# Batched cross-attention over long contexts with keys and queries split into bf16

A Trainium2 kernel in raw Bass, and a series of changes to it. Each change is traced through the code, then its result is given.

The kernel takes eight batches through a four-stage pipeline: `steps` calls `step(prep, rate, att, fin)`, and a `Fori` of two trips carries the middle batches. Within a step each compute engine walks slots of the 52 attention units, and `PREP_SLOT` and `RATE_SLOT` place the projection pieces, which pass through PSUM banks `M0` and `M1`. The tensor engine writes scores to three banks in turn, the scalar engine takes their Exp into `pr`, the vector engine reduces and forms residuals, and Pool splits keys and queries into bf16 parts. The sync engine stores those parts to DRAM and loads them back stacked in `ka` and `qa`. Semaphores order the engines: most thresholds are the batch number times the increments per batch plus an index, and `wait` emits nothing for a value of zero or less.

## The inputs

The reference program's inputs, by name, type and shape:

~~~text
x: float32 [8, 256, 160]
ctx_768: float32 [8, 1601, 96]
L0_xattn_w_q: float32 [160, 160]
L0_xattn_w_k: float32 [160, 96]
L0_xattn_w_v: float32 [160, 96]
L0_xattn_w_k_dis: float32 [160, 96]
L0_xattn_w_v_dis: float32 [160, 96]
L0_xattn_w_gate: float32 [1, 96]
L0_xattn_b_gate: float32 [1]
L0_xattn_anat_gate_logit: float32 []
L0_xattn_dis_gate_logit: float32 []
L0_xattn_w_out: float32 [160, 160]
L0_xattn_b_out: float32 [160]
L1_xattn_Wq: float32 [160, 160]
L1_xattn_Wk: float32 [96, 160]
L1_xattn_Wv: float32 [96, 160]
L1_xattn_Wq_ca: float32 [4, 160]
L1_xattn_Wk_ca: float32 [96, 160]
L1_xattn_Wv_ca: float32 [96, 160]
L1_xattn_Wout: float32 [160, 160]
L1_xattn_b_out: float32 [160]
~~~

## The kernel

This version passes the check below. Parts that the changes do not touch are left out, as marked.

~~~python
import numpy as np
import concourse.bass as bass
from concourse import mybir
from contextlib import ExitStack
B, S, D, C, NKEY, NCA = 8, 256, 160, 96, 1597, 4
NCTX = NKEY + NCA
P = 128
QT = S // P
H0, D0, T0 = 20, 8, 16
HA = P // D0
HB = H0 - HA
H1, D1 = 8, 20
G, HG = 2, 4
PAD = 32
KT = -(-NKEY // P)
LAST = NKEY - (KT - 1) * P
CH = 400
NCH = 4
KW = CH * NCH
NC2 = 96
CT = H1 * NC2 // P
HALF = 2
UNITS = G * KT * (HG // HALF)
ST = 3
NP = 4
PARTS_K = (0, 0, 0, 1, 1, 2)
PARTS_Q = (0, 1, 2, 0, 1, 0)
TERMS = len(PARTS_K)
KR = TERMS * D1
SPLIT_A = 6 * D1
SPLIT_B = D - SPLIT_A
W128 = dict(ident=128, spread=128, mask_a=HA, mask_b=HB, mask_h=HG, mask_v=64, mask_v4=32, b0p=G,
            b1n=D, logits=3, wq0=G * D, wo0a=G * P, wo0b=G * P, wq1=G * 2 * SPLIT_A,
            wqpp=G * G * P, wo1=G * D, mask_v2=G * P)
W96 = dict(wk0=D, wkd0=D, wv0=D, wvd0=D, wg=1, repeat=S, wk1=SPLIT_A + 64, wv1=D, wkca=G * P,
           wvca=G * P, wqca=G * P)
def offsets(table):
    at, out = 0, {}
    for name, n in table.items():
        out[name] = (at, at + n)
        at += n
    return out, at
O128, N128 = offsets(W128)
O96, N96 = offsets(W96)
PREP_SLOT = {0: "small", 2: "q0", 4: "s0", 6: "s1", 8: "s2", 10: "k0", 12: "k1", 14: "k2",
             16: "t0", 18: "t1", 20: "t2", 22: "z", 25: "h", 28: "q1", 30: "k3", 32: "kb0",
             34: "kb1", 37: "hn"}
PREP = [PREP_SLOT[n] for n in sorted(PREP_SLOT)]
RATE_SLOT = {2: "ca", 4: "caq", 8: "v0", 10: "cs0", 12: "cs1", 16: "cs2", 18: "v1", 20: "v2",
             24: "ct0", 26: "ct1", 28: "m0", 30: "ct2", 32: "c1", 34: "v3", 36: "c2", 40: "v4",
             42: "sc", 46: "pe", 48: "zc", 51: "m1"}
RATE = [RATE_SLOT[n] for n in sorted(RATE_SLOT)]
DEN1, OUT, DEN0 = 6, 14, 38
MAX_SLOTS = 47
NRATE, NPREP = len(RATE), len(PREP)
KEYS = ["k0", "k1", "k2", "k3", "kb0", "kb1"]
NMAX = H1 * QT * NCH
PREP_LINKS = 9
RATE_LINKS = 9
KSTORES = 7
class Batch:
    def __init__(self, i, c):
        self.i, self.c, self.par = i, c, c % 2
    @property
    def n(self):
        return 2 * self.i + self.c
    @property
    def half(self):
        return self.i + self.c // 2
def wait(eng, sem, value):
    if not (isinstance(value, int) and value <= 0):
        eng.wait_ge(sem, value)
def steps(eng, step):
    one = lambda c: Batch(0, c)
    step(one(0), None, None, None)
    step(one(1), one(0), None, None)
    step(one(2), one(1), one(0), None)
    with eng.Fori(0, 2) as i:
        for c in (1, 2):
            step(Batch(i, c + 2), Batch(i, c + 1), Batch(i, c), Batch(i, c - 1))
    step(one(7), one(6), one(5), one(4))
    step(None, one(7), one(6), one(5))
    step(None, None, one(7), one(6))
    step(None, None, None, one(7))
def program(nc, x_t, ctx_t, ca_n, w128, w96, out):
    fp32, bf16 = mybir.dt.float32, mybir.dt.bfloat16
    ALU, ACT, AX = mybir.AluOpType, mybir.ActivationFunctionType, mybir.AxisListType
# ... lines 88 to 90 left out
    with ctx:
        def sb(name, shape, dt=fp32):
            return ctx.enter_context(nc.sbuf_tensor(name, shape, dt))
        def sem(name):
            return ctx.enter_context(nc.semaphore(name))
        wp = sb("wp", [P, N128])
        wc = sb("wc", [C, N96])
        def W(name, rows=P):
            return wp[0:rows, O128[name][0]:O128[name][1]]
        def Wc(name, rows=C):
            return wc[0:rows, O96[name][0]:O96[name][1]]
        cT = [sb(f"cT{p}", [C, NCTX]) for p in range(2)]
# ... lines 103 to 111 left out
        vb4 = sb("vb4", [P, 32])
        q0a = sb("q0a", [P, S])
        q0b = sb("q0b", [HB * D0, S])
        e0 = sb("e0", [P, QT, 2 * H0 * T0])
        m0x = sb("m0x", [P, QT, 2 * H0])
        d0 = sb("d0", [P, QT, 2 * H0])
        pT0 = sb("pT0", [P, 5, S])
        z0a = sb("z0a", [P, S])
        z0b = sb("z0b", [HB * D0, S])
        hT = [sb(f"hT{p}", [P, G, S]) for p in range(2)]
        hn = [sb(f"hn{p}", [P, QT, G * P]) for p in range(2)]
        res = [sb(f"res{p}", [P, QT, D]) for p in range(2)]
        qs = e0[0:SPLIT_A, 0, 0:2 * S]
        qsp = sb("qsp", [SPLIT_A, 3, 2 * S], bf16)
        kr = sb("kr", [P, 2, CH])
        qr = sb("qr", [SPLIT_A, 2 * S])
        kspa = sb("kspa", [SPLIT_A, 3, KW], bf16)
        kspb = sb("kspb", [P, 3, 2, CH], bf16)
        ka = [sb(f"ka{p}", [KR + 3, H1, KW], bf16) for p in range(2)]
        qa = [sb(f"qa{p}", [KR + 3, H1, S], bf16) for p in range(2)]
        mx = sb("mx", [P, H1 * QT, NCH])
        nm = sb("nm", [P, H1 * QT])
        mr = sb("mr", [HG * QT, P])
        msp = sb("msp", [HG * QT, 3, P], bf16)
        v = [sb(f"v{p}", [P, KT, H1, PAD]) for p in range(2)]
        pr = sb("pr", [P, NP, HALF * S])
        k2b = sb("k2b", [P, G, HG, NCA])
        v2b = sb("v2b", [H1 * NCA, G * P])
        caq = sb("caq", [P, G, NC2])
        caqb = sb("caqb", [P, G, HG, NC2])
        cm = sb("cm", [P, CT])
# ... lines 143 to 150 left out
        p2e = sb("p2e", [H1 * NCA, S])
        zc = [sb(f"zc{p}", [P, G, S]) for p in range(2)]
        us = sb("us", [P, G, S])
        rb = sb("rb", [P, G, S])
        o1 = rb[:, :, :].rearrange("p g s -> p (g s)")[:, 0:QT * D]
        bank = [ctx.enter_context(nc.psum_tensor(f"bank{n}", [P, 512], fp32)) for n in range(8)]
        U, SX, M0, M1 = bank[3], bank[4:6], bank[6], bank[7]
        kscr = nc.dram_tensor("kscr", (2, 3, D, KW), bf16).ap()
        qscr = nc.dram_tensor("qscr", (2, 3, D, S), bf16).ap()
        mscr = nc.dram_tensor("mscr", (G, 3, HG * QT, P), bf16).ap()
        w_loaded = sem("w_loaded")
        in_loaded = [sem(f"in_loaded{p}") for p in range(2)]
        ones_loaded = sem("ones_loaded")
        consts = sem("consts")
        m0_full, m0_read = sem("m0_full"), sem("m0_read")
        m1_full, m1_read = sem("m1_full"), sem("m1_read")
        fin_full, fin_read = sem("fin_full"), sem("fin_read")
        sev_ready = sem("sev_ready")
        gz_ready, gz_exp = sem("gz_ready"), sem("gz_exp")
        prep_chain = sem("prep_chain")
        rate_chain = sem("rate_chain")
        split_chain = sem("split_chain")
        query_chain = sem("query_chain")
        z_chain = sem("z_chain")
        e0_exp, w0_ready, p0_ready = sem("e0_exp"), sem("w0_ready"), sem("p0_ready")
        tok0_ready, tok2_ready = sem("tok0_ready"), sem("tok2_ready")
        k1_ready = sem("k1_ready")
        ksp_ready, qsp_ready = sem("ksp_ready"), sem("qsp_ready")
        kscr_done, qscr_done = sem("kscr_done"), sem("qscr_done")
        kq_loaded = [[sem(f"kq_loaded{p}{g}") for g in range(G)] for p in range(2)]
        sx_full, sx_read = sem("sx_full"), sem("sx_read")
        msp_ready = sem("msp_ready")
        mscr_done = sem("mscr_done")
        m_loaded = [sem(f"m_loaded{g}") for g in range(G)]
        st_full, exp_done, pv_done = sem("st_full"), sem("exp_done"), sem("pv_done")
        caqb_ready, cm_ready = sem("caqb_ready"), sem("cm_ready")
        cden_ready, pc_ready = sem("cden_ready"), sem("pc_ready")
        s2_exp, p2_ready = sem("s2_exp"), sem("p2_ready")
# ... lines 189 to 194 left out
        def chunks_of(k):
            return [(n // (QT * NCH), n // NCH % QT, n % NCH, n)
                    for n in range(NMAX) if n * MAX_SLOTS // NMAX == k]
        def unit(k):
            return k // (KT * 2), k // 2 % KT, k % 2
        def st_bank(b, k):
            return bank[(k + b.par) % ST]
        def last_use(b, k):
            if k >= ST:
                return k - ST
            return next(n for n in (-1, -2, -3) if (UNITS + n + 1 - b.par) % ST == (k + b.par) % ST)
        def on_its_own(eng):
            eng.sem_inc(passed, 1)
        block = ctx.enter_context(nc.Block())
        @block.sync
        def _(sp):
            def load_inputs(b):
                p = b.par
                sp.dma_start(cT[p][:, :], ctx_t[bass.ds(b.n, 1)].rearrange("a c n -> (a c) n"))\
                  .then_inc(in_loaded[p], 16)
                sp.dma_start(hT[p][:, :, :], x_t[bass.ds(b.n, 1)].rearrange("a p g s -> (a p) g s"))\
                  .then_inc(in_loaded[p], 16)
                sp.dma_start(can[p][:, :], ca_n[bass.ds(b.n, 1)].rearrange("a t c -> (a t) c"))\
                  .then_inc(in_loaded[p], 16)
# ... lines 219 to 225 left out
            def load_parts(b, g, stack, scr, parts):
                wait(sp, st_full, UNITS * (b.n - 2) + (g + 1) * (UNITS // G))
                on_its_own(sp)
                for t in range(TERMS):
                    src = scr[b.par, parts[t]].rearrange("(g h d) n -> g d h n", g=G, h=HG)[g]
                    sp.dma_start(stack[b.par][t * D1:(t + 1) * D1, g * HG:(g + 1) * HG, :], src)\
                      .then_inc(kq_loaded[b.par][g], 16)
            def step(prep, rate, att, fin):
# ... lines 234 to 241 left out
                if prep:
                    wait(sp, kq_loaded[prep.par][1], 16 * 2 * TERMS * prep.half)
                    on_its_own(sp)
                    sp.wait_ge(qsp_ready, prep.n + 1)
                    on_its_own(sp)
                    dst = qscr[prep.par].rearrange("a r n -> r a n")
                    sp.dma_start(dst[0:SPLIT_A], qsp[:, :, 0:S]).then_inc(qscr_done, 16)
                    sp.dma_start(dst[SPLIT_A:D], qsp[0:SPLIT_B, :, S:2 * S]).then_inc(qscr_done, 16)
                    sp.wait_ge(qscr_done, 32 * (prep.n + 1))
                    on_its_own(sp)
                    load_parts(prep, 0, qa, qscr, PARTS_Q)
                    sp.wait_ge(ksp_ready, len(KEYS) * prep.n + NCH)
                    on_its_own(sp)
                    sp.dma_start(kscr[prep.par].rearrange("a r n -> r a n")[0:SPLIT_A], kspa[:, :, :])\
                      .then_inc(kscr_done, 16)
                    sp.wait_ge(ksp_ready, len(KEYS) * (prep.n + 1))
                    on_its_own(sp)
                    for u in range(2):
# ... lines 260 to 265 left out
                    if not (isinstance(prep.n, int) and prep.n in (0, B - 1)):
                        sp.wait_ge(m1_full, rate_no(rate, "v4"))
                        on_its_own(sp)
                        sp.wait_ge(res_ready, rate.n + 1)
# ... lines 270 to 275 left out
        def _(pe):
            def mm(o, lhs, rhs, start=True, stop=True):
                return nc.tensor.matmul(o, lhs, rhs, start=start, stop=stop)
# ... lines 279 to 283 left out
            def prep_piece(b, name):
                p, at = b.par, PREP.index(name)
                wait(pe, m0_read, NPREP * b.n + at)
                wk = [Wc("wk0"), Wc("wkd0")]
                wv = [Wc("wv0"), Wc("wvd0")]
# ... lines 289 to 353 left out
            def rate_piece(b, name):
                p, at = b.par, RATE.index(name)
                wait(pe, m1_read, NRATE * b.n + at)
                if name[0] == "v":
                    for t in range(3 * int(name[1]), min(3 * int(name[1]) + 3, KT)):
# ... lines 359 to 414 left out
                last.then_inc(m1_full, 1)
            def max_scores(b, k):
                p = b.par
                for h, t, c, n in chunks_of(k):
                    if n % (HG * QT * NCH) == 0:
                        pe.wait_ge(kq_loaded[p][h // HG], 16 * 2 * TERMS * (b.half + 1))
                    wait(pe, sx_read, NMAX * b.n + n - 1)
                    w = min(CH, NKEY - c * CH)
                    mm(SX[n % 2][:, 0:w], qa[p][0:KR, h, t * P:(t + 1) * P], ka[p][0:KR, h, c * CH:c * CH + w])\
                        .then_inc(sx_full, 1)
            def scores(b, k):
                p = b.par
                g, t, u = unit(k)
                if k % (UNITS // G) == 0:
                    pe.wait_ge(m_loaded[g], 16 * (b.n + 1))
                wait(pe, exp_done, UNITS * b.n + last_use(b, k) + 1)
                rows = P if t < KT - 1 else LAST
                for j in range(HALF):
                    h = g * HG + HALF * u + j
                    last = mm(st_bank(b, k)[0:rows, j * S:(j + 1) * S], ka[p][:, h, t * P:t * P + rows],
                              qa[p][:, h, :])
                last.then_inc(st_full, 1)
            def values(b, k):
                p = b.par
                g, t, u = unit(k)
                if k % (UNITS // G) == 0:
                    if g == 0:
                        pe.wait_ge(m1_read, rate_no(b, "v4"))
                    wait(pe, u_read, G * b.n + g)
                pe.wait_ge(exp_done, UNITS * b.n + k + 1)
                rows = P if t < KT - 1 else LAST
                if rows < P:
                    on_its_own(pe)
                for j in range(HALF):
                    q = HALF * u + j
                    last = mm(U[PAD * q:PAD * (q + 1), g * S:(g + 1) * S], v[p][0:rows, t, g * HG + q, :],
                              pr[0:rows, k % NP, j * S:(j + 1) * S], t == 0, t == KT - 1)
                last.then_inc(pv_done, 1)
            def denominators(b, g):
                pe.wait_ge(u_read, G * b.n + g + 1)
                wait(pe, fin_read, 3 * b.n + g)
                mm(M1[:, 0:S], W("spread"), us[:, g, :]).then_inc(fin_full, 1)
            def project(b):
                pe.wait_ge(z1_ready, G * (b.n + 1))
                pe.wait_ge(fin_read, 3 * b.n + 2)
                for t in range(QT):
                    for g in range(G):
                        last = mm(M1[:, t * D:(t + 1) * D], us[:, g, t * P:(t + 1) * P],
                                  W("wo1").rearrange("p (g d) -> p g d", g=G)[:, g, :], g == 0, g == G - 1)
                last.then_inc(fin_full, 1)
            def step(prep, rate, att, fin):
                for k in range(UNITS):
                    if att:
                        scores(att, k)
                        if k % 2 and k > 2:
                            values(att, k - 3)
                            values(att, k - 2)
                    if rate:
                        max_scores(rate, k)
                    if prep and k in PREP_SLOT:
                        prep_piece(prep, PREP_SLOT[k])
                    if rate and k in RATE_SLOT:
                        if fin and k > DEN1:
                            pe.wait_ge(fin_read, 3 * fin.n + (2 if k < OUT else 3))
                        if att and k > DEN0:
                            pe.wait_ge(fin_read, 3 * att.n + 1)
                        rate_piece(rate, RATE_SLOT[k])
                    if fin and k in (DEN1, OUT) or att and k == DEN0:
                        before = RATE[sum(n < k for n in RATE_SLOT) - 1]
                        pe.wait_ge(m1_read, rate_no(rate, before) if rate else NRATE * B)
                    if fin and k == DEN1:
                        denominators(fin, 1)
                    if fin and k == OUT:
                        project(fin)
                    if att and k == DEN0:
                        denominators(att, 0)
                if att:
                    values(att, UNITS - 2)
                    values(att, UNITS - 1)
            steps(pe, step)
        @block.scalar
        def _(act):
            def f(o, i, func=ACT.Copy, **kw):
                return nc.scalar.activation(o, i, func, **kw)
            def prep_piece(b, name):
                if name in ("k0", "k1", "k2", "k3", "kb0", "kb1"):
                    act.wait_ge(m0_full, prep_no(b, name))
                    wait(act, kscr_done, 16 * KSTORES * b.n)
                    n = int(name[-1])
                    if len(name) == 2:
                        f(kspa[:, 0, n * CH:(n + 1) * CH], M0[0:SPLIT_A, 0:CH]).then_inc(k1_ready, 1)
                    else:
                        f(kspb[:, 0, n, :], M0[:, 0:CH]).then_inc(k1_ready, 1)
                elif name == "q0":
                    act.wait_ge(m0_full, prep_no(b, name))
                    f(q0a[:, :], M0[:, 0:S], scale=SC0)
                    f(q0b[:, :], M0[0:HB * D0, S:2 * S], scale=SC0).then_inc(m0_read, 1)
                elif name in ("t0", "t1", "t2"):
                    act.wait_ge(m0_full, prep_no(b, name))
                    n = int(name[1])
                    w = 1 if n == 2 else 2
                    f(pT0[:, 2 * n:2 * n + w, :].rearrange("p a s -> p (a s)"), M0[:, 0:w * S]).then_inc(m0_read, 1)
                elif name == "z":
                    act.wait_ge(m0_full, prep_no(b, name))
                    f(z0a[:, :], M0[:, 0:S])
                    f(z0b[:, :], M0[0:32, S:2 * S]).then_inc(m0_read, 1)
                elif name == "hn":
                    act.wait_ge(m0_full, prep_no(b, name))
                    f(hn[b.par][:, :, :].rearrange("p t d -> p (t d)"), M0[:, :]).then_inc(m0_read, 1)
                elif name == "q1":
                    act.wait_ge(m0_full, prep_no(b, name))
                    wait(act, qsp_ready, b.n)
                    f(qs, M0[0:SPLIT_A, :], scale=SC1).then_inc(m0_read, 1)
            def rate_piece(b, name):
                p = b.par
                if name[0] == "v":
                    act.wait_ge(m1_full, rate_no(b, name))
                    wait(act, pv_done, UNITS * (b.n - 1))
                    n = int(name[1])
                    t0, t1 = 3 * n, min(3 * n + 3, KT)
# ... lines 535 to 538 left out
                elif name == "caq":
                    act.wait_ge(m1_full, rate_no(b, name))
                    wait(act, caqb_ready, b.n)
                    f(caq[:, :, :].rearrange("p g c -> p (g c)"), M1[:, 0:G * NC2], scale=SC1).then_inc(m1_read, 1)
                elif name[:2] == "cs":
                    n = int(name[2])
# ... lines 545 to 564 left out
                elif name == "zc":
                    act.wait_ge(m1_full, rate_no(b, name))
                    wait(act, z1_ready, G * (b.n - 1))
                    f(zc[p][:, :, :].rearrange("p g s -> p (g s)"), M1[:, :]).then_inc(m1_read, 1)
            def copy_u(b, g):
                act.wait_ge(pv_done, UNITS * b.n + (g + 1) * (UNITS // G))
                wait(act, fin_full, 3 * b.n)
                f(us[:, g, :], U[:, g * S:(g + 1) * S]).then_inc(u_read, 1)
            def step(prep, rate, att, fin):
                if fin:
                    copy_u(fin, 1)
                for n in range(UNITS + 1):
# ... lines 577 to 588 left out
                    if rate and k == 43:
                        act.wait_ge(m1_read, rate_no(rate, "sc"))
                        e = p2[:, :, :].rearrange("p h t -> p (h t)")
                        f(e, e, ACT.Exp).then_inc(s2_exp, 1)
                    if att and k == 27:
                        copy_u(att, 0)
                    if att and n < UNITS:
                        act.wait_ge(st_full, UNITS * att.n + n + 1)
                        wait(act, pv_done, UNITS * att.n + n - NP + 1)
                        rows = P if unit(n)[1] < KT - 1 else LAST
                        f(pr[0:rows, n % NP, :], st_bank(att, n)[0:rows, :], ACT.Exp).then_inc(exp_done, 1)
            act.wait_ge(ones_loaded, 32)
            steps(act, step)
        @block.vector
        def _(dve):
            dve.wait_ge(w_loaded, 32)
            mult, add, sub = ALU.mult, ALU.add, ALU.subtract
            def tt(o, a, b, op):
                return nc.vector.tensor_tensor(o, a, b, op)
            def prep_piece(b, name):
                p = b.par
                full = lambda: dve.wait_ge(m0_full, prep_no(b, name))
                if name == "small":
                    full()
                    lg = W("logits")
                    at = PREP_LINKS * b.n
                    nc.vector.tensor_scalar(gz[:, 0:1], M0[:, 352:353], 1.0 / T0, lg[:, 0:1], mult, add)\
                        .then_inc(prep_chain, 1)
                    dve.wait_ge(prep_chain, at + 1)
                    nc.vector.tensor_scalar(gz[:, 1:2], gz[:, 0:1], -1.0, lg[:, 2:3], mult, sub)\
                        .then_inc(prep_chain, 1)
                    dve.wait_ge(prep_chain, at + 2)
                    tt(gz[:, 0:1], gz[:, 0:1], lg[:, 1:2], sub).then_inc(gz_ready, 1)
                    for s in range(2):
                        tt(kb0a[:, s], M0[:, s * T0:(s + 1) * T0].unsqueeze(1).broadcast_to([P, HA, T0]),
                           W("mask_a").unsqueeze(2).broadcast_to([P, HA, T0]), mult)
                        tt(kb0b[:, s],
                           M0[0:32, 32 + s * T0:32 + (s + 1) * T0].unsqueeze(1).broadcast_to([32, HB, T0]),
                           W("mask_b", 32).unsqueeze(2).broadcast_to([32, HB, T0]), mult)
                    tt(vb0[:, :, :], M0[:, 64:320].rearrange("p (c n) -> p c n", c=4),
                       W("mask_v").unsqueeze(1).broadcast_to([P, 4, 64]), mult)
                    tt(vb4[:, :], M0[:, 320:352], W("mask_v4"), mult).then_inc(m0_read, 1)
                elif name[0] == "k":
                    full()
                    n = int(name[-1])
                    at = KEYS.index(name)
                    dve.wait_ge(k1_ready, len(KEYS) * b.n + at + 1)
                    wait(dve, ksp_ready, len(KEYS) * b.n + at - 1)
                    first = kspa[:, 0, n * CH:(n + 1) * CH] if len(name) == 2 else kspb[:, 0, n, :]
                    rows = SPLIT_A if len(name) == 2 else P
                    tt(kr[0:rows, at % 2, :], M0[0:rows, 0:CH], first, sub).then_inc(m0_read, 1)
                elif name in ("s0", "s1", "s2"):
                    full()
                    wait(dve, qsp_ready, b.n)
                    n = int(name[1])
                    wait(dve, m0_read, NPREP * (b.n - 1) + PREP.index("t2") + 1)
                    if n < 2:
                        src = M0[:, :].rearrange("p (g k) -> p g k", k=T0)
                        dst = e0[:, n, 0:512].rearrange("p (g k) -> p g k", k=T0)
                        m = m0x[:, n, 0:2 * HA]
                        mb = m.unsqueeze(2).broadcast_to([P, 2 * HA, T0])
                    else:
                        src = M0[:, 0:256].rearrange("p (t g k) -> p t g k", t=QT, k=T0)
                        dst = e0[:, :, 512:640].rearrange("p t (g k) -> p t g k", k=T0)
                        m = m0x[:, :, 2 * HA:2 * H0]
                        mb = m.unsqueeze(3).broadcast_to([P, QT, 2 * HB, T0])
                    nc.vector.reduce_max(m, src, AX.X).then_inc(prep_chain, 1)
                    dve.wait_ge(prep_chain, PREP_LINKS * b.n + 5 + n)
                    tt(dst, src, mb, sub).then_inc(m0_read, 1)
                elif name == "h":
                    full()
                    for g in range(G):
                        last = nc.vector.scalar_tensor_tensor(out=hT[p][:, g, :], in0=M0[:, g * S:(g + 1) * S],
                                                              scalar=W("b0p")[:, g:g + 1], in1=hT[p][:, g, :],
                                                              op0=add, op1=add)
                    last.then_inc(m0_read, 1)
            def rate_piece(b, name):
# ... lines 666 to 668 left out
                if name == "ca":
                    full()
                    for g in range(G):
                        tt(k2b[:, g], M1[:, g * NCA:(g + 1) * NCA].unsqueeze(1).broadcast_to([P, HG, NCA]),
                           W("mask_h").unsqueeze(2).broadcast_to([P, HG, NCA]), mult)
                    tt(v2b[:, :], M1[0:H1 * NCA, S:2 * S], W("mask_v2", H1 * NCA), mult).then_inc(m1_read, 1)
                elif name[:2] == "cs":
                    full()
# ... lines 677 to 679 left out
                elif name == "sc":
# ... lines 681 to 683 left out
                    dve.wait_ge(rate_chain, base + 4)
                    tt(p2[:, :, :], s, m2[:, :].unsqueeze(2).broadcast_to([NC2, H1, NCA]), sub).then_inc(m1_read, 1)
                elif name in ("m0", "m1"):
                    g = int(name[1])
                    full()
                    wait(dve, mscr_done, 16 * (G * b.n + g))
                    at = base + (1, 7)[g]
                    m = M1[0:HG * QT, 0:P]
                    nc.vector.tensor_copy(msp[:, 0, :], m).then_inc(rate_chain, 1)
                    dve.wait_ge(rate_chain, at + 1)
                    tt(mr[:, :], m, msp[:, 0, :], sub).then_inc(m1_read, 1)
                    dve.wait_ge(m1_read, rate_no(b, name))
                    nc.vector.tensor_copy(msp[:, 1, :], mr[:, :]).then_inc(rate_chain, 1)
                    dve.wait_ge(rate_chain, at + 2)
                    tt(msp[:, 2, :], mr[:, :], msp[:, 1, :], sub).then_inc(msp_ready, 1)
            def group_max(b, g):
                n = HG * QT
                dve.wait_ge(sx_read, NMAX * b.n + (g + 1) * n * NCH)
                nc.vector.tensor_reduce(nm[:, g * n:(g + 1) * n], mx[:, g * n:(g + 1) * n, :], AX.X, ALU.max,
                                        negate=True).then_inc(rate_chain, 1)
            def step(prep, rate, att, fin):
# ... lines 705 to 707 left out
                for slot in range(UNITS + 1):
# ... lines 709 to 711 left out
                    if prep and k == 2:
                        dve.wait_ge(gz_exp, prep.n + 1)
                        nc.vector.tensor_scalar_add(gate[:, :], gate[:, :], 1.0).then_inc(prep_chain, 1)
                        dve.wait_ge(prep_chain, PREP_LINKS * prep.n + 3)
                        nc.vector.reciprocal(gate[:, :], gate[:, :]).then_inc(prep_chain, 1)
                    if prep and k == 10:
                        dve.wait_ge(e0_exp, prep.n + 1)
                        nc.vector.reduce_sum(d0[:, :, :], e0[:, :, :].rearrange("p t (g k) -> p t g k", k=T0), AX.X)\
                            .then_inc(prep_chain, 1)
                        dve.wait_ge(prep_chain, PREP_LINKS * prep.n + 8)
                        nc.vector.reciprocal(d0[:, :, :], d0[:, :, :]).then_inc(prep_chain, 1)
                        dve.wait_ge(prep_chain, PREP_LINKS * prep.n + 9)
                        for s in range(2):
                            for o, n in ((s * HA, HA), (2 * HA + s * HB, HB)):
# ... lines 726 to 733 left out
                    if rate and k == 18:
                        dve.wait_ge(m1_read, rate_no(rate, "cs2"))
                        nc.vector.reciprocal(cm[:, :], cden[:, :]).then_inc(cden_ready, 1)
                    if rate and k == 44:
                        base = RATE_LINKS * rate.n + 4
                        dve.wait_ge(s2_exp, rate.n + 1)
                        dve.wait_ge(m1_read, rate_no(rate, "sc"))
                        nc.vector.reduce_sum(d2[:, :], p2[:, :, :], AX.X).then_inc(rate_chain, 1)
                        dve.wait_ge(rate_chain, base + 1)
# ... lines 743 to 746 left out
                    for b, g, at in ((fin, 1, DEN1), (att, 0, DEN0)):
                        if b and k == at:
                            dve.wait_ge(fin_full, 3 * b.n + g + 1)
                            wait(dve, out_stored, 16 * b.n)
                            nc.vector.reciprocal(rb[:, g, :], M1[:, 0:S]).then_inc(fin_read, 1)
                    if fin and k == OUT:
# ... lines 753 to 762 left out
            steps(dve, step)
        @block.gpsimd
        def _(pool):
            def tt(o, a, b, op):
                return nc.gpsimd.tensor_tensor(o, a, b, op)
            nc.gpsimd.memset(kspa[0:3, 0, :], 1.0).then_inc(consts, 1)
            for p in range(2):
                nc.gpsimd.memset(v[p][:, :, :, D1 + 1:PAD], 0.0)
                nc.gpsimd.memset(v[p][:, :, :, D1:D1 + 1], 1.0).then_inc(consts, 1)
            pool.wait_ge(w_loaded, 32)
            def split(b, name):
                at = KEYS.index(name)
                n = int(name[-1])
                if len(name) == 2:
                    rows, parts = SPLIT_A, [kspa[:, a, n * CH:(n + 1) * CH] for a in range(3)]
                else:
                    rows, parts = P, [kspb[:, a, n, :] for a in range(3)]
                pool.wait_ge(m0_read, prep_no(b, name))
                on_its_own(pool)
                nc.gpsimd.tensor_copy(parts[1], kr[0:rows, at % 2, :]).then_inc(split_chain, 1)
                pool.wait_ge(split_chain, len(KEYS) * b.n + at + 1)
                tt(parts[2], kr[0:rows, at % 2, :], parts[1], ALU.subtract).then_inc(ksp_ready, 1)
            def split_queries(b):
                at = 3 * b.n
                pool.wait_ge(m0_read, prep_no(b, "q1"))
                wait(pool, qscr_done, 32 * b.n)
                on_its_own(pool)
                nc.gpsimd.tensor_copy(qsp[:, 0, :], qs).then_inc(query_chain, 1)
                pool.wait_ge(query_chain, at + 1)
                tt(qr[:, :], qs, qsp[:, 0, :], ALU.subtract).then_inc(query_chain, 1)
                pool.wait_ge(query_chain, at + 2)
                on_its_own(pool)
                nc.gpsimd.tensor_copy(qsp[:, 1, :], qr[:, :]).then_inc(query_chain, 1)
                pool.wait_ge(query_chain, at + 3)
                tt(qsp[:, 2, :], qr[:, :], qsp[:, 1, :], ALU.subtract).then_inc(qsp_ready, 1)
            def load_maxima(b, g):
                pool.wait_ge(msp_ready, G * b.n + g + 1)
                wait(pool, m_loaded[g], 16 * b.n)
                on_its_own(pool)
                pool.dma_start(mscr[g].rearrange("a r q -> r a q"), msp[:, :, :]).then_inc(mscr_done, 16)
                pool.wait_ge(mscr_done, 16 * (G * b.n + g + 1))
                on_its_own(pool)
                pool.dma_start(qa[b.par][KR:KR + 3, g * HG:(g + 1) * HG, :],
                               mscr[g].rearrange("a (h t) q -> a h (t q)", t=QT)).then_inc(m_loaded[g], 16)
            def normalise(b, g):
                pool.wait_ge(fin_read, 3 * b.n + g + 1)
                tt(us[:, g, :], us[:, g, :], rb[:, g, :], ALU.mult).then_inc(z_chain, 1)
                pool.wait_ge(z_chain, G * b.n + g + 1)
                tt(us[:, g, :], us[:, g, :], zc[b.par][:, g, :], ALU.add).then_inc(z1_ready, 1)
            def step(prep, rate, att, fin):
                for slot in range(UNITS + 1):
                    k = slot - 1
                    if prep and slot == 0:
                        pool.wait_ge(in_loaded[prep.par], 48 * (prep.half + 1))
                        wait(pool, m0_full, NPREP * (prep.n - 1) + 1)
                        on_its_own(pool)
                        for s, t in enumerate((T0, 0)):
                            last = nc.gpsimd.tensor_copy(
                                tok0[:, s], cT[prep.par][:, t:t + T0].unsqueeze(1).broadcast_to([C, 8, T0]))
                        last.then_inc(tok0_ready, 1)
                    if rate and slot == 0:
                        wait(pool, m1_full, NRATE * (rate.n - 1) + RATE.index("ca") + 1)
                        on_its_own(pool)
                        nc.gpsimd.tensor_copy(tok2[:, :, :], cT[rate.par][:, NKEY:NCTX].unsqueeze(1)
# ... lines 827 to 838 left out
                    if rate and k == 16:
                        pool.wait_ge(m0_read, prep_no(rate, "hn"))
                        wait(pool, fin_read, 3 * (rate.n - 1))
                        for t in range(QT):
                            last = tt(res[rate.par][:, t, :].rearrange("p (h d) -> p h d", d=D1),
# ... lines 844 to 846 left out
                    if rate and k == 5:
                        pool.wait_ge(m1_read, rate_no(rate, "caq"))
                        for g in range(G):
                            last = tt(caqb[:, g], caq[:, g, :].unsqueeze(1).broadcast_to([P, HG, NC2]),
# ... lines 851 to 863 left out
def kernel(x, ctx_768, L0_xattn_w_q, L0_xattn_w_k, L0_xattn_w_v, L0_xattn_w_k_dis, L0_xattn_w_v_dis,
# ... lines 865 to 869 left out
    def cols(a):
        a = np.asarray(a)
        out = np.zeros((*a.shape[:-1], G, HG, PAD), a.dtype)
        out[..., :D1] = a.reshape(*a.shape[:-1], G, HG, D1)
        return out.reshape(*a.shape[:-1], G * P)
    def rows(a):
        return cols(np.asarray(a).T).reshape(-1, G, P).transpose(2, 1, 0)
    def table(n, widths, at, items):
        out = np.zeros((n, sum(widths.values())), np.float32)
        for name, a in items.items():
            a = np.asarray(a)
            a = a.reshape(a.shape[0], -1)
            out[:a.shape[0], at[name][0]:at[name][0] + a.shape[1]] = a
        return out
# ... lines 884 to 918 left out
    aps = [nc.dram_tensor(n, a.shape, mybir.dt.from_np(a.dtype), kind="ExternalInput").ap()
           for n, a in arrays.items()]
    out = nc.dram_tensor("out", (B, S, D), mybir.dt.float32, kind="ExternalOutput").ap()
# ... lines 922 to 924 left out
~~~

## The check

Each version is built for the chip and then run in the instruction-level simulator with its race detector on. The run must end, and the outputs must be finite and agree with the reference within bounds. A version can fail by a data race (a PSUM bank conflict among them), a semaphore race, a deadlock, NaN or inf, wrong values, a read of memory that it has not written, or a refusal by the build. The simulator fills memory that was never written with NaN and refuses most reads of bytes that still belong to an earlier tile.

## Change 1, to the kernel above

~~~diff
--- before.py
+++ after.py
@@ -431,7 +431,7 @@
                 rows = P if t < KT - 1 else LAST
                 for j in range(HALF):
                     h = g * HG + HALF * u + j
-                    last = mm(st_bank(b, k)[0:rows, j * S:(j + 1) * S], ka[p][:, h, t * P:t * P + rows],
+                    last = mm(bank[k % ST][0:rows, j * S:(j + 1) * S], ka[p][:, h, t * P:t * P + rows],
                               qa[p][:, h, :])
                 last.then_inc(st_full, 1)
             def values(b, k):
@@ -469,8 +469,6 @@
                         if k % 2 and k > 2:
                             values(att, k - 3)
                             values(att, k - 2)
-                    if rate:
-                        max_scores(rate, k)
                     if prep and k in PREP_SLOT:
                         prep_piece(prep, PREP_SLOT[k])
                     if rate and k in RATE_SLOT:
@@ -488,6 +486,8 @@
                         project(fin)
                     if att and k == DEN0:
                         denominators(att, 0)
+                    if rate:
+                        max_scores(rate, k)
                 if att:
                     values(att, UNITS - 2)
                     values(att, UNITS - 1)
~~~

The change makes `scores` write `bank[k % ST]` in place of `st_bank(b, k)`, and moves `max_scores` to the end of each tensor-engine slot. Two things are to be checked: whether the bank `scores` writes is the one the Exp reads and `last_use` guards for both values of `b.par`, and whether every wait now ahead of `max_scores` can be met without that slot's maxima.

`st_bank(b, k)` is `bank[(k + b.par) % ST]`, and the Exp reads `st_bank(att, n)`. In even batches `b.par` is 0 and `bank[k % ST]` is the same bank. In batch 1 `scores` writes units 0 and 1 to banks 0 and 1, while their Exps read banks 1 and 2.

Before unit 1 of batch 1, `last_use(b, 1)` is -2, so `scores` asks for `exp_done` of 51; `values(att, UNITS - 1)` of batch 0 had already asked for 52. The Exp of unit 0 makes the count 53. It is released by unit 0's `st_full` and reads bank 1 while unit 1's matmul writes bank 1. The Trainium skill's page "PSUM — Partial Sum Buffer" says two engines on one bank and quadrant collide without arbitration. That Exp also reads batch 0's leftover scores, but wrong values would show only in the final outputs.

Chunks 0 to 31 are issued by slot 22, before "m0" at 28, and chunk 63 at slot 46, before "m1" at 51. Moving the call inside its slot keeps that. The run breaks on the bank conflict.

Verdict: it fails with a data race.

Result: the version failed with a data race.

~~~text
PsumBankConflict: PSUM bank conflict (core 0): PE WRITE(bank1) and the earlier Activation READ(bank1) both use PSUM bank 1, partitions 0-31, and nothing orders them: the earlier instruction is Activation instruction #146 and engine PE is only synchronized with Activation instructions through #144. Two engines may not access one 2048-byte PSUM bank within the same 32-partition quadrant at the same time, reads included and whether or not their bytes overlap (here partitions 0-127 on Activation and 0-127 on PE): the bank is one single-ported RAM per partition and the hardware does not arbitrate. On trn2 the NEFF runs to completion and NRT reports TRAINIUM_NC_ERROR_TYPE_PSUM_COLLISION (NRT_EXEC_COMPLETED_WITH_ERR, code 1004), a colliding read can return corrupted data and a colliding Activation or DVE write is mostly dropped; measured for every pairing of a PE write, an Activation read or write and a DVE read or write in one block, clean across quadrants and across banks. Order the two with a semaphore wait, or put them on different banks. (neuron-cc's scheduler fences such pairs, in a pass concourse does not run; Tile serializes the accesses to each PSUM bank.)
[cut]
~~~

## Change 2, to the kernel above

~~~diff
--- before.py
+++ after.py
@@ -58,6 +58,7 @@
 PREP_LINKS = 9
 RATE_LINKS = 9
 KSTORES = 7
+KQ_LINKS = 9
 class Batch:
     def __init__(self, i, c):
         self.i, self.c, self.par = i, c, c % 2
@@ -124,7 +125,7 @@
         qs = e0[0:SPLIT_A, 0, 0:2 * S]
         qsp = sb("qsp", [SPLIT_A, 3, 2 * S], bf16)
         kr = sb("kr", [P, 2, CH])
-        qr = sb("qr", [SPLIT_A, 2 * S])
+        qr = kr[0:SPLIT_A, :, :].rearrange("p a n -> p (a n)")[:, 0:2 * S]
         kspa = sb("kspa", [SPLIT_A, 3, KW], bf16)
         kspb = sb("kspb", [P, 3, 2, CH], bf16)
         ka = [sb(f"ka{p}", [KR + 3, H1, KW], bf16) for p in range(2)]
@@ -170,7 +171,6 @@
         prep_chain = sem("prep_chain")
         rate_chain = sem("rate_chain")
         split_chain = sem("split_chain")
-        query_chain = sem("query_chain")
         z_chain = sem("z_chain")
         e0_exp, w0_ready, p0_ready = sem("e0_exp"), sem("w0_ready"), sem("p0_ready")
         tok0_ready, tok2_ready = sem("tok0_ready"), sem("tok2_ready")
@@ -634,6 +634,7 @@
                     at = KEYS.index(name)
                     dve.wait_ge(k1_ready, len(KEYS) * b.n + at + 1)
                     wait(dve, ksp_ready, len(KEYS) * b.n + at - 1)
+                    wait(dve, qsp_ready, b.n)
                     first = kspa[:, 0, n * CH:(n + 1) * CH] if len(name) == 2 else kspb[:, 0, n, :]
                     rows = SPLIT_A if len(name) == 2 else P
                     tt(kr[0:rows, at % 2, :], M0[0:rows, 0:CH], first, sub).then_inc(m0_read, 1)
@@ -780,21 +781,21 @@
                 pool.wait_ge(m0_read, prep_no(b, name))
                 on_its_own(pool)
                 nc.gpsimd.tensor_copy(parts[1], kr[0:rows, at % 2, :]).then_inc(split_chain, 1)
-                pool.wait_ge(split_chain, len(KEYS) * b.n + at + 1)
+                pool.wait_ge(split_chain, KQ_LINKS * b.n + at + 1)
                 tt(parts[2], kr[0:rows, at % 2, :], parts[1], ALU.subtract).then_inc(ksp_ready, 1)
             def split_queries(b):
-                at = 3 * b.n
+                at = KQ_LINKS * b.n + len(KEYS)
                 pool.wait_ge(m0_read, prep_no(b, "q1"))
                 wait(pool, qscr_done, 32 * b.n)
                 on_its_own(pool)
-                nc.gpsimd.tensor_copy(qsp[:, 0, :], qs).then_inc(query_chain, 1)
-                pool.wait_ge(query_chain, at + 1)
-                tt(qr[:, :], qs, qsp[:, 0, :], ALU.subtract).then_inc(query_chain, 1)
-                pool.wait_ge(query_chain, at + 2)
+                nc.gpsimd.tensor_copy(qsp[:, 0, :], qs).then_inc(split_chain, 1)
+                pool.wait_ge(split_chain, at + 1)
+                tt(qr, qs, qsp[:, 0, :], ALU.subtract).then_inc(split_chain, 1)
+                pool.wait_ge(split_chain, at + 2)
                 on_its_own(pool)
-                nc.gpsimd.tensor_copy(qsp[:, 1, :], qr[:, :]).then_inc(query_chain, 1)
-                pool.wait_ge(query_chain, at + 3)
-                tt(qsp[:, 2, :], qr[:, :], qsp[:, 1, :], ALU.subtract).then_inc(qsp_ready, 1)
+                nc.gpsimd.tensor_copy(qsp[:, 1, :], qr).then_inc(split_chain, 1)
+                pool.wait_ge(split_chain, at + 3)
+                tt(qsp[:, 2, :], qr, qsp[:, 1, :], ALU.subtract).then_inc(qsp_ready, 1)
             def load_maxima(b, g):
                 pool.wait_ge(msp_ready, G * b.n + g + 1)
                 wait(pool, m_loaded[g], 16 * b.n)
~~~

The change lays `qr` over `kr`, adds a vector wait on `qsp_ready`, and counts the links of `split` and `split_queries` on `split_chain`, nine per batch. Two things are to be checked: whether Pool issues those links in the order the `split_chain` thresholds assume, and whether no vector write of `kr` can fall between the first write and last read of `qr`.

`split` raises `split_chain` once per key, and `split_queries` three times from `at = KQ_LINKS * b.n + len(KEYS)`, so its thresholds count all six keys first. `PREP_SLOT` puts "q1" at 28, after "k2" at 14 and before "k3", "kb0" and "kb1" at 30, 32 and 34. Pool's waits follow that order: `m0_read` 14 for "q1", 15 for "k3".

In batch 0 the chain stands at 3 when `split_queries` begins, and its first copy makes 4. It then waits for 7. The missing links belong to the splits of k3, kb0 and kb1, queued behind it on Pool. `ksp_ready` stays at 3. The vector engine passes k3 (needs 2) and kb0 (needs 3), and stops at kb1, which needs 4. `m0_read` stays at 16, so the tensor engine's "hn" waits for 17 and the scalar engine waits for `m0_full` of 18.

The added `wait(dve, qsp_ready, b.n)` is 0 in batch 0 and emits nothing, so k3's write of `kr[:, 1, :]` is unordered against `qr`. That second fault never shows, because the write of `qr` stands behind the wait for 7: a deadlock.

Verdict: it deadlocks.

Result: the version deadlocked.

~~~text
DeadlockException: Deadlock detected!
simulate(): machine quiescent with 37 timeline(s) still parked — deadlock:
  core 0 I-5181: parked on SemWait { wait: SyncWait { sync_type: semaphore, id: 105, ant_name: Some("m0_full"), wait_mode: sem_ge_imm, wait_value: Some(18), wait_reg: None }, receive_overhead_ns: 8 }
  core 0 I-5183: parked on DeviceAcquire { device: Engine { engine: Activation, component: WAIT_STAGE }, role: OTHER, parts: DeviceParts { mask: 65535, mode: 0 } }
  core 0 I-5185: parked on DeviceAcquire { device: Engine { engine: Activation, component: WAIT_STAGE }, role: OTHER, parts: DeviceParts { mask: 65535, mode: 0 } }
  core 0 I-5186: parked on DeviceAcquire { device: Engine { engine: Activation, component: WAIT_STAGE }, role: OTHER, parts: DeviceParts { mask: 65535, mode: 0 } }
[cut]
~~~

## Change 3, to the kernel above

~~~diff
--- before.py
+++ after.py
@@ -634,6 +634,7 @@
                     at = KEYS.index(name)
                     dve.wait_ge(k1_ready, len(KEYS) * b.n + at + 1)
                     wait(dve, ksp_ready, len(KEYS) * b.n + at - 1)
+                    wait(dve, qsp_ready, b.n)
                     first = kspa[:, 0, n * CH:(n + 1) * CH] if len(name) == 2 else kspb[:, 0, n, :]
                     rows = SPLIT_A if len(name) == 2 else P
                     tt(kr[0:rows, at % 2, :], M0[0:rows, 0:CH], first, sub).then_inc(m0_read, 1)
~~~

The change adds, before the vector engine's residual subtraction into `kr`, a wait for `qsp_ready` to reach `b.n`. Two things are to be checked: whether `split_queries` of the preceding batch can finish without any vector work queued behind this wait, and whether `b.n` is the number of `qsp_ready` increments due by then in every batch, including the first and those inside `Fori`.

The vector engine's "k0" of batch n first runs `full()`. The tensor engine's "k0" is `PREP` index 5 and issues only after `wait(pe, m0_read, NPREP * b.n + at)`, count 18n + 5. That count includes the subtractions of "s0", "s1" and "s2" of batch n, and each of those stands behind the existing `wait(dve, qsp_ready, b.n)`. The later key pieces need higher counts still. So once `full()` returns, `qsp_ready` has already reached `b.n`, and the new wait holds back nothing: `split_queries` of batch n - 1 finished before "s0" was processed, with no key piece of batch n ahead of it.

`split_queries` raises `qsp_ready` once per call, on its last `tt`, and is used once per batch, so batches 0 to n - 1 give n. In batch 0 the value is the integer 0 and `wait` emits nothing. Inside `Fori` the prep batch is `Batch(i, c + 2)` with `n` equal to 2i + c + 2: 3, 4, 5 and 6, evaluated each trip; batch 7 waits for 7. Each threshold is exactly the number due, so every wait is met and the stored data are unchanged.

Verdict: it passes the check.

Result: the version passed the check.

## Change 4, on top of change 3

~~~diff
--- before.py
+++ after.py
@@ -58,6 +58,7 @@
 PREP_LINKS = 9
 RATE_LINKS = 9
 KSTORES = 7
+KQ_LINKS = 9
 class Batch:
     def __init__(self, i, c):
         self.i, self.c, self.par = i, c, c % 2
@@ -124,7 +125,7 @@
         qs = e0[0:SPLIT_A, 0, 0:2 * S]
         qsp = sb("qsp", [SPLIT_A, 3, 2 * S], bf16)
         kr = sb("kr", [P, 2, CH])
-        qr = sb("qr", [SPLIT_A, 2 * S])
+        qr = kr[0:SPLIT_A, :, :].rearrange("p a n -> p (a n)")[:, 0:2 * S]
         kspa = sb("kspa", [SPLIT_A, 3, KW], bf16)
         kspb = sb("kspb", [P, 3, 2, CH], bf16)
         ka = [sb(f"ka{p}", [KR + 3, H1, KW], bf16) for p in range(2)]
@@ -170,7 +171,6 @@
         prep_chain = sem("prep_chain")
         rate_chain = sem("rate_chain")
         split_chain = sem("split_chain")
-        query_chain = sem("query_chain")
         z_chain = sem("z_chain")
         e0_exp, w0_ready, p0_ready = sem("e0_exp"), sem("w0_ready"), sem("p0_ready")
         tok0_ready, tok2_ready = sem("tok0_ready"), sem("tok2_ready")
@@ -788,14 +788,14 @@
                 pool.wait_ge(m0_read, prep_no(b, "q1"))
                 wait(pool, qscr_done, 32 * b.n)
                 on_its_own(pool)
-                nc.gpsimd.tensor_copy(qsp[:, 0, :], qs).then_inc(query_chain, 1)
-                pool.wait_ge(query_chain, at + 1)
-                tt(qr[:, :], qs, qsp[:, 0, :], ALU.subtract).then_inc(query_chain, 1)
-                pool.wait_ge(query_chain, at + 2)
+                nc.gpsimd.tensor_copy(qsp[:, 0, :], qs).then_inc(split_chain, 1)
+                pool.wait_ge(split_chain, at + 1)
+                tt(qr, qs, qsp[:, 0, :], ALU.subtract).then_inc(split_chain, 1)
+                pool.wait_ge(split_chain, at + 2)
                 on_its_own(pool)
-                nc.gpsimd.tensor_copy(qsp[:, 1, :], qr[:, :]).then_inc(query_chain, 1)
-                pool.wait_ge(query_chain, at + 3)
-                tt(qsp[:, 2, :], qr[:, :], qsp[:, 1, :], ALU.subtract).then_inc(qsp_ready, 1)
+                nc.gpsimd.tensor_copy(qsp[:, 1, :], qr).then_inc(split_chain, 1)
+                pool.wait_ge(split_chain, at + 3)
+                tt(qsp[:, 2, :], qr, qsp[:, 1, :], ALU.subtract).then_inc(qsp_ready, 1)
             def load_maxima(b, g):
                 pool.wait_ge(msp_ready, G * b.n + g + 1)
                 wait(pool, m_loaded[g], 16 * b.n)
~~~

The change lays `qr` over `kr`, moves the links of `split_queries` from `query_chain` to `split_chain`, and defines `KQ_LINKS`. Two things are to be checked: whether the `split_chain` thresholds in `split` and `split_queries` count the increments of both functions in Pool's order, and whether vector writes of `kr` stay clear of the time `split_queries` uses `qr`, within a batch as well as across batches.

Both functions now raise `split_chain`, six links from `split` and three from `split_queries` per batch. `split` still waits for `len(KEYS) * b.n + at + 1`, `split_queries` keeps `at = 3 * b.n`, and `KQ_LINKS` enters neither.

In batch 0 the first `split_chain` wait of `split_queries` is therefore for 1. It starts at `m0_read` 14, which counts the vector piece "k2"; that piece waited for `ksp_ready` of 1, so k0's split is done and its link already stands on the chain. The wait passes while `nc.gpsimd.tensor_copy(qsp[:, 0, :], qs)` may still be writing, and the following subtract reads `qsp[:, 0, :]`. The Trainium skill's page "GPSIMD Engine Reference" describes stale reads across Pool cores; here each core reads its own partitions, but the check's detector requires the order all the same.

`wait(dve, qsp_ready, b.n)` keeps the previous batch's queries clear of `kr`. Within batch 0 it is 0, so "k3" may write `kr[:, 1, :]`, which shares 112 columns with `qr`. That second fault involves this same subtract, whose read of `qsp` is already unordered: a data race on `qsp`.

Verdict: it fails with a data race.

Result: the version failed with a data race.

~~~text
RaceCondition: Single-core race (core 0)
READ(qsp) without proper synchronization with prior op WRITE(qsp) which is Pool instruction #20, but this READ is only synchronized with Pool instructions through #18.
Prior Instruction I-9067 :  PL TensorCopy out=[dt.bfloat16@qsp_set:[[1536, 120], [1, 512]]] in=[dt.float32@e0_set:[[1280, 120], [1, 512]]]  update:S[split_chain]++1
Current Instruction I-9069 :  PL TensorTensor wait:S[split_chain]>=1 out=[dt.float32@kr_set:[[800, 120], [1, 512]]] in=[dt.float32@e0_set:[[1280, 120], [1, 512]], dt.bfloat16@qsp_set:[[1536, 120], [1, 512]]] op=AluOpType.subtract  update:S[split_chain]++1
~~~
